# A change to a kernel

A Trainium2 kernel in raw Bass. Each change is traced through the code before it is run; then its result is given, and at the end why.

## The inputs

From the reference program:

~~~python
kernel_name = 'mk_seq_postln_d4_jaxref_r8_20bae8'
~~~

The reference program's inputs, by name, type and shape:

~~~text
L0_attn_x: float32 [4, 512, 128]
L0_attn_Wq: float32 [1024, 128]
L0_attn_Wk: float32 [1024, 128]
L0_attn_Wv: float32 [1024, 128]
L0_attn_Wa: float32 [1024, 128]
L0_attn_ba: float32 [1024]
L0_attn_Wb: float32 [16, 128]
L0_attn_bb: float32 [16]
L0_attn_Wg: float32 [1024, 128]
L0_attn_Wo: float32 [128, 1024]
L0_attn_qcw: float32 [1024, 1, 4]
L0_attn_qcb: float32 [1024]
L0_attn_kcw: float32 [1024, 1, 4]
L0_attn_kcb: float32 [1024]
L0_attn_vcw: float32 [1024, 1, 4]
L0_attn_vcb: float32 [1024]
L0_attn_ln_w: float32 [64]
L0_attn_ln_b: float32 [64]
L0_ffn_w1_w: float32 [512, 128]
L0_ffn_w1_s: float32 [512]
L0_ffn_w2_w: float32 [512, 128]
L0_ffn_w2_s: float32 [512]
L0_ffn_h1_w: float32 [512, 512]
L0_ffn_h1_s: float32 [512]
L0_ffn_h2_w: float32 [512, 512]
L0_ffn_h2_s: float32 [512]
L0_ffn_w3_w: float32 [128, 512]
L0_ffn_w3_s: float32 [128]
L1_attn_Wq: float32 [128, 128]
L1_attn_bq: float32 [128]
L1_attn_Wk: float32 [128, 128]
L1_attn_bk: float32 [128]
L1_attn_Wv: float32 [128, 128]
L1_attn_bv: float32 [128]
L1_attn_Wo: float32 [128, 128]
L1_attn_bo: float32 [128]
L1_attn_Wpk: float32 [128, 128]
L1_attn_bpk: float32 [128]
L1_attn_Wpq: float32 [128, 128]
L1_attn_bpq: float32 [128]
L1_attn_rel_emb: float32 [128, 128]
L1_ffn_t_emb: float32 [4, 128]
L1_ffn_sw1: float32 [128, 256]
L1_ffn_sb1: float32 [256]
L1_ffn_sw3: float32 [128, 256]
L1_ffn_sb3: float32 [256]
L1_ffn_sw2: float32 [256, 128]
L1_ffn_sb2: float32 [128]
L1_ffn_w1: float32 [8, 128, 128]
L1_ffn_b1: float32 [8, 128]
L1_ffn_w2: float32 [8, 128, 128]
L1_ffn_b2: float32 [8, 128]
L2_attn_time_maa_x: float32 [1, 1, 128]
L2_attn_time_maa_w: float32 [1, 1, 128]
L2_attn_time_maa_k: float32 [1, 1, 128]
L2_attn_time_maa_v: float32 [1, 1, 128]
L2_attn_time_maa_r: float32 [1, 1, 128]
L2_attn_time_maa_w1: float32 [128, 128]
L2_attn_time_maa_w2: float32 [4, 32, 128]
L2_attn_time_decay: float32 [1, 1, 128]
L2_attn_time_decay_w1: float32 [128, 64]
L2_attn_time_decay_w2: float32 [64, 128]
L2_attn_time_faaaa: float32 [8, 16]
L2_attn_W_r: float32 [128, 128]
L2_attn_W_k: float32 [128, 128]
L2_attn_W_v: float32 [128, 128]
L2_attn_W_o: float32 [128, 128]
L2_attn_ln_g: float32 [128]
L2_attn_ln_b: float32 [128]
L2_ffn_W: float32 [128, 128]
L2_ffn_b: float32 [128]
L2_ffn_V_r: float32 [128, 32]
L2_ffn_C: float32 [128, 32]
L3_attn_wq: float32 [128, 128]
L3_attn_wk: float32 [128, 128]
L3_attn_wv: float32 [128, 128]
L3_ffn_Ws1: float32 [128, 512]
L3_ffn_bs1: float32 [512]
L3_ffn_Ws2: float32 [256, 128]
L3_ffn_bs2: float32 [128]
L3_ffn_We1: float32 [12, 128, 768]
L3_ffn_be1: float32 [12, 768]
L3_ffn_We2: float32 [12, 384, 128]
L3_ffn_be2: float32 [12, 128]
L3_ffn_Wr: float32 [128, 12]
L3_ffn_br: float32 [12]
~~~

## The kernel

This version passes the check below. Parts that the changes do not touch are left out, as marked.

~~~python
import itertools
from contextlib import ExitStack
import numpy as np
import concourse.bass as bass
from concourse import mybir
F32 = mybir.dt.float32
BF16 = mybir.dt.bfloat16
ALU = mybir.AluOpType
ACT = mybir.ActivationFunctionType
AXX = mybir.AxisListType.X
P = 128
B, T = 4, 512
# ... lines 13 to 35 left out
    loaded = c.sem("start_loaded")
# ... lines 37 to 52 left out
def layernorm(c, loads):
# ... lines 54 to 59 left out
    with ExitStack() as ctx:
        D = c.sb(f"ln_D{base}", [P, B, T], ctx)
        Q = c.sb(f"ln_Q{base}", [P, B, T], ctx)
# ... lines 63 to 124 left out
def load_all(eng, sem, pairs):
    for dst, src in pairs:
        eng.dma_start(dst, src).then_inc(sem, 16)
    return 16 * len(pairs)
def ternary_ffn(c):
# ... lines 130 to 132 left out
    loaded, tiles = c.sem("tf_loaded"), c.sem("tf_tiles")
# ... lines 134 to 136 left out
    for b in range(B):
        for m in ORDER:
# ... lines 139 to 141 left out
            for side in range(2):
                tile["first", b, m, side] = len(tile) + 1
# ... lines 144 to 150 left out
    SPAN, ROW = 64, 256
    c.bands = [[c.nc.dram_tensor(f"da_bands{i}{j}", (UNITS * P * ROW,), F32, kind="Internal").ap() for j in range(2)] for i in range(2)]
    with ExitStack() as ctx:
# ... lines 154 to 163 left out
        pairs = [(w1[:, :], d["tf_w1"]), (w2[:, :], d["tf_w2"]), (s[:, :], d["tf_s"]), (h1[:, :, :], d["tf_h1"]),
                 (h2[:, :, :], d["tf_h2"]), (w3[:, :, :], d["tf_w3"])]
# ... lines 166 to 168 left out
        def _(eng):
            eng.wait_ge(loaded, 16 * len(pairs))
            blank = c.X[:, 0, PAD + T:PAD + T + SPAN].unsqueeze(1).to_broadcast([P, UNITS, SPAN])
            for pair in c.bands:
                for side, buf in enumerate(pair):
                    dst = bass.AP(buf.tensor, buf.offset + (ROW - SPAN) * side, [[ROW, P], [P * ROW, UNITS], [1, SPAN]])
# ... lines 175 to 177 left out
        def _(eng):
            def first(b, m):
                cols = slice(m * P, (m + 1) * P)
                for side, w in enumerate((w1, w2)):
                    eng.matmul(c.ps[:, 2 * m + side, :], w[:, cols], c.X[:, b, PAD:PAD + T], start=True, stop=True).then_inc(tiles, 1)
            def hidden(b, layer, w, hid, ks):
                for i, k in enumerate(ks):
# ... lines 185 to 209 left out
        def _(eng):
            eng.wait_ge(loaded, 16 * len(pairs))
            for b in range(B):
# ... lines 213 to 215 left out
                for layer, out in enumerate((H2, H3)):
# ... lines 217 to 237 left out
def hashed_ffn(c):
# ... lines 239 to 243 left out
    loaded, tiles, outs = c.sem("hf_loaded"), c.sem("hf_tiles"), c.sem("hf_outs")
    silus, gelus, gated = c.sem("hf_silus"), c.sem("hf_gelus"), c.sem("hf_gated")
    prepared, scaled, chain = c.sem("hf_prepared"), c.sem("hf_scaled"), c.sem("hf_chain")
    with ExitStack() as ctx:
# ... lines 248 to 259 left out
        pairs = [(sw1[:, :], d["hf_sw1"]), (sw3[:, :], d["hf_sw3"]), (sw2[:, :, :], d["hf_sw2"]), (w1[:, :, :], d["hf_w1"]),
                 (w2[:, :, :], d["hf_w2"]), (bias[:, :], d["hf_bias"])]
# ... lines 262 to 267 left out
        def _(eng):
            eng.wait_ge(loaded, 16 * len(pairs))
            for b in range(B):
                if b >= 2:
                    eng.wait_ge(gated, HS * (b - 1))
                for m in range(HS):
                    for k, w in enumerate((sw1, sw3)):
# ... lines 275 to 277 left out
            for r in range(E):
                for j, e in enumerate((first[r], second[r])):
# ... lines 280 to 294 left out
        def _(eng):
# ... lines 296 to 301 left out
            for r in range(E):
                for j, e in enumerate((first[r], second[r])):
# ... lines 304 to 338 left out
    loaded, merged, weight, tiles = c.sem("lf_loaded"), c.sem("lf_merged"), c.sem("lf_weight"), c.sem("lf_tiles")
# ... lines 340 to 345 left out
        pairs = [(W[:, :], d["lf_W"]), (V[:, :], d["lf_V"]), (C[:, :], d["lf_C"]), (bias[:, :], d["lf_b"])]
# ... lines 347 to 364 left out
def routed_ffn(c):
    d = c.dram
    E, HR, HS = 12, 3, 2
    NT = N // P
    TAU = 1.5
    SLOTS = (2 * N + E * (P - 1)) // P
# ... lines 371 to 379 left out
    with ExitStack() as ctx:
# ... lines 381 to 419 left out
        offset = c.sb("rf_offset", [P, SLOTS, 2 * HR], ctx)
# ... lines 421 to 432 left out
        pairs = [(Wr[:, :], d["rf_Wr"]), (br[:, :], d["rf_br"]), (order[:, :], d["rf_order"]), (marks[:, :], d["rf_marks"]),
                 (below[:, :], d["rf_below"]), (going_on[:, :], d["rf_going_on"]), (limits[:, :], d["rf_limits"]),
                 (numbers[:, :], d["rf_numbers"]), (experts[:, :], d["rf_experts"]),
                 (be2[:, :], d["rf_be2"]), (bias[:, :], d["rf_bias"]), (Ws1[:, :, :], d["rf_Ws1"]), (Ws2[:, :, :], d["rf_Ws2"])]
# ... lines 437 to 447 left out
        def _(eng):
            eng.wait_ge(s["scattered"], 16 * 2 * NT)
            for i, (first, last) in enumerate(FETCH):
# ... lines 451 to 454 left out
            for b in range(B):
                span = slice(b * 4, b * 4 + 4)
# ... lines 457 to 461 left out
        def _(eng):
# ... lines 463 to 468 left out
            for k in range(2):
                for t in range(NT):
                    eng.indirect_dma_start(slots, bass.IndirectOffsetOnAxis(rows[:, k, t:t + 1], 0), XT[:, k, t, :], None)\
                       .then_inc(s["scattered"], 16)
            for j in range(SLOTS):
                eng.wait_ge(s["fetched"], 16 * (j // 4 + 1))
                eng.wait_ge(s["kept"], j + 1)
                eng.indirect_dma_start(results, bass.IndirectOffsetOnAxis(XS[:, j, P:P + 1].bitcast(U32), 0), Y[:, j, :], None)\
# ... lines 477 to 479 left out
        def _(eng):
# ... lines 481 to 514 left out
            def second(j):
# ... lines 516 to 519 left out
                for m in range(HR):
                    mm = eng.matmul(ps[:, 6 + j % 2, 0:P], A[:, j % 2, m, :], We2[:, bass.ds(e * (HR * P) + m * P, P)],
# ... lines 522 to 568 left out
        def _(eng):
# ... lines 570 to 590 left out
            def gelu(j):
# ... lines 592 to 594 left out
                for m in range(HR):
                    ins = eng.activation(G[:, j % 2, m, :], ps[:, 2 + j % 2, m * P:(m + 1) * P], ACT.Gelu, bias=offset[:, j, HR + m:HR + m + 1])
# ... lines 597 to 605 left out
        def _(eng):
# ... lines 607 to 683 left out
            step(eng.tensor_reduce(offset[:, :, :], picked, AXX, ALU.add))
# ... lines 685 to 690 left out
            def bring(j):
# ... lines 692 to 694 left out
                eng.tensor_copy(W1[:, j % 2, :], We1[:, bass.ds(e * (2 * HR * P), 2 * HR * P)]).then_inc(s["brought"], 1)
# ... lines 696 to 700 left out
            for j in range(SLOTS):
# ... lines 702 to 705 left out
                for m in range(HR):
                    ins = eng.scalar_tensor_tensor(A[:, j % 2, m, :], ps[:, 4 + j % 2, m * P:(m + 1) * P], offset[:, j, m:m + 1], G[:, j % 2, m, :],
# ... lines 708 to 716 left out
def rwkv_attention(c):
# ... lines 718 to 720 left out
    BEHIND = 3
    loaded, chain = c.sem("rw_loaded"), c.sem("rw_chain")
# ... lines 723 to 725 left out
    with ExitStack() as ctx:
# ... lines 727 to 749 left out
        Q = c.sb("rw_Q", [P, 2, T], ctx)
        pairs = [(maa[:, :], d["rw_maa"]), (w1[:, :], d["rw_w1"]), (w2[:, :], d["rw_w2"]), (dw1[:, :], d["rw_dw1"]),
                 (dw2[:, :], d["rw_dw2"]), (Wrkv[:, :, :], d["rw_Wrkv"]), (Wo[:, :], d["rw_Wo"]),
                 (spread[:, :, :], d["rw_spread"]), (gather[:, :, :], d["rw_gather"]), (heads[:, :], d["rw_heads"])]
# ... lines 754 to 761 left out
        def _(eng):
# ... lines 763 to 783 left out
            def states(b):
                for j in range(HS + BEHIND):
# ... lines 786 to 789 left out
                    if j >= BEHIND:
                        k = j - BEHIND
# ... lines 792 to 935 left out
HEADS = 16
DH = P // HEADS
QUAD = 4
GROUPS = HEADS // QUAD
QT = T // P
UNITS = QT * QUAD
def rotary_attention(c):
    d = c.dram
    NITER = B * GROUPS
    SIDES, PARTS, ROWS = 2, 3, 64
# ... lines 946 to 956 left out
    SLOTS = ROWS // DH
# ... lines 958 to 960 left out
    with ExitStack() as ctx:
# ... lines 962 to 966 left out
        split = bf16("ra_split", [P, SIDES, PARTS, T], ctx)
# ... lines 968 to 971 left out
        shifts = bf16("ra_shifts", [UNITS, PARTS, P], ctx)
# ... lines 973 to 976 left out
        zero = bf16("ra_zero", [PARTS, QUAD * T], ctx)
        ps = c.ps
        packed_ones = 1.0019378662109375
        def packed_rows(tile):
            return tile[ROWS:, :, :, :].rearrange("p g h t -> p (g h t)").bitcast(F32)
# ... lines 982 to 994 left out
        REPEATED = ((0, 0, 3), (1, 3, 3), (2, 6, 2))
        CYCLED = ((0, 3), (3, 3), (6, 2))
# ... lines 997 to 1013 left out
        def _(eng):
# ... lines 1015 to 1019 left out
            def write_keys(b):
                eng.wait_ge(s["split"], b * SIDES + 2)
                for first, count in CYCLED:
                    eng.dma_start(parts[b % 2][1, first:first + count].rearrange("i p t -> p i t"),
                                  split[:, 1, 0:count, :]).then_inc(s["written"], 16)
            def pack(m):
# ... lines 1026 to 1028 left out
                eng.dma_start(QS[ROWS:ROWS + PARTS, g, :, :].rearrange("p h t -> p (h t)"), zero[:, :]).then_inc(s[f"packed{m % 3}"], 16)
                eng.wait_ge(s["written"], 16 * WRITES * (b + 1))
                for tile, side in ((QS, 0), (KS, 1)):
                    buf = parts[b % 2][side, 0]
                    src = bass.AP(buf.tensor, buf.offset + g * QUAD * T, [[HEADS * T, ROWS], [1, QUAD * T]])
                    eng.dma_start(tile[0:ROWS, g, :, :].rearrange("p h t -> p (h t)"), src).then_inc(s[f"packed{m % 3}"], 16)
            def shift_rows(m):
                g = m % GROUPS
                eng.wait_ge(s["parted"], m + 1)
                for part in range(PARTS):
                    dst = QS[ROWS + part:ROWS + part + 1, g, :, :].rearrange("p h (t q) -> p (h t) q", t=QT)
                    eng.dma_start(dst, shifts[:, part, :]).then_inc(s["shifts"], 16)
            write_queries(0)
            write_keys(0)
# ... lines 1043 to 1045 left out
            write_keys(1)
            shift_rows(0)
            for m in range(NITER):
# ... lines 1049 to 1053 left out
                if g == 0 and b and b + 1 < B:
                    write_queries(b + 1)
                    write_keys(b + 1)
            for m in range(NITER - 3, NITER):
                eng.wait_ge(s[f"packed{m % 3}"], 16 * PACKS * (m // 3 + 1))
            eng.wait_ge(s["shifts"], 16 * PARTS * NITER)
        @block.tensor
        def _(eng):
# ... lines 1062 to 1084 left out
            def turn(m):
                b, g = m // GROUPS, m % GROUPS
                eng.wait_ge(s["maxima"], UNITS * (m + 1))
                if m:
# ... lines 1089 to 1092 left out
                    elif g == 1 and b:
                        eng.wait_ge(s["divided"], divided(b - 1) + PIECES)
                    elif g == 2 and b + 1 < B:
                        eng.wait_ge(s["values"], COPIED * (b + 2))
                    elif g == 2:
                        eng.wait_ge(s["divided"], divided(b))
                    elif g == 3 and b + 2 < B:
# ... lines 1100 to 1104 left out
            def transposed(V):
                m, v = V // UNITS, V % UNITS
                g, k, h = m % GROUPS, v // QUAD, v % QUAD
                if v == 0:
                    eng.wait_ge(s["shifts"], 16 * PARTS * (m + 1))
# ... lines 1110 to 1113 left out
            def mix(m, k):
# ... lines 1115 to 1120 left out
                for h in range(QUAD):
                    rows = slice(32 * h, 32 * h + 32)
# ... lines 1123 to 1176 left out
        def _(eng):
# ... lines 1178 to 1185 left out
            def values(b):
# ... lines 1187 to 1189 left out
                src = ps[:, token_bank(b), :].rearrange("p (k g h c) -> p g k h c", k=QT, g=GROUPS, c=DH)
                for g in range(GROUPS):
                    at = 16 * (g % 2)
                    dst = V[:, b % 2, :, g, :].rearrange("p k (h c) -> p k h c", c=32)[:, :, :, at:at + DH]
                    eng.activation(dst, src[:, g, :, :, :], ACT.Copy).then_inc(s["values"], 1)
            def keep(m):
                eng.wait_ge(s["turned"], m + 1)
                if m:
                    eng.wait_ge(s["parted"], m)
                    eng.wait_ge(s["shifts"], 16 * PARTS * m)
# ... lines 1200 to 1275 left out
        def _(eng):
# ... lines 1277 to 1295 left out
            def invert(b, bank, i, pieces):
                cols = slice(i * T // pieces, (i + 1) * T // pieces)
# ... lines 1298 to 1340 left out
def relative_attention(c):
    d, nc = c.dram, c.nc
    SPAN, BAND = 64, 192
    ROW = SPAN + BAND
# ... lines 1345 to 1348 left out
    AHEAD, BEHIND, STAGES, RING = 5, 2, 3, 6
    LEAD = AHEAD * QUAD
    PARTS, BLOCKS, ROWS, FIXED, UPPER = 3, 8, 64, 96, 67
    QUERIES, KEYS = range(2)
    SIDES = 2
    SELECTED = 10
    JUMPED = SELECTED + 3
    TABLED = JUMPED + 4 + 4
    CLEARED, BLANKED = 9, 2
    CASTS, POOLED, SIDED, PROJECTED = 5, 7, 3, 4
    TABLE_PRODUCTS = 2
    names = ("loaded", "written", "packed0", "packed1", "wrote0", "wrote1", "wrote2", "windows0", "windows1", "projected", "ab", "cleared",
             "scores", "probs_t", "mixed", "wide_t", "placed", "tables", "sided", "maxima", "probs_v", "inverted",
             "normed", "added_up", "cast", "ab_copied", "exps", "probs_s", "wide_c", "pooled", "wide", "blanked")
    s = {n: c.sem("da_" + n) for n in names}
    scale = (DH * 3) ** -0.5
    Wq, Wk, Wv = range(3)
    PK, PQ = 2, 3
    parts = [nc.dram_tensor(f"da_parts{i}", (SIDES, GROUPS, BLOCKS * QUAD * DH, T), BF16, kind="Internal").ap() for i in range(2)]
    steps = [nc.dram_tensor(f"da_steps{i}", (2 * HEADS, PARTS, T), BF16, kind="Internal").ap() for i in range(2)]
    table_parts = nc.dram_tensor("da_table_parts", (2, BLOCKS, P, BAND), BF16, kind="Internal").ap()
    fixed_parts = nc.dram_tensor("da_fixed_parts", (HEADS, PARTS, BAND), BF16, kind="Internal").ap()
    def skewed(buf, t, half):
        first = (t * QUAD * P + half * 64) * ROW + SPAN
        return bass.AP(buf.tensor, buf.offset + first, [[ROW - 1, 64], [P * ROW, QUAD], [1, BAND]])
    def bf16(name, shape, ctx):
        return ctx.enter_context(nc.sbuf_tensor(name, shape, BF16))
    with ExitStack() as ctx:
# ... lines 1377 to 1381 left out
        heads = c.sb("da_heads", [P, HEADS], ctx)
# ... lines 1383 to 1386 left out
        pairs = [(Wp, d["da_Wp"]), (rel, d["da_rel"]), (bias[:, :], d["da_bias"]), (W[:, :, :], d["da_W"]), (heads[:, :], d["da_heads"]),
                 (bv[:, :], d["da_bv"]), (bo[:, :], d["da_bo"]), (place[:, :, :], d["da_place"])]
        AT = bf16("da_AT", [P, HEADS, BAND], ctx)
        Q = bf16("da_Q", [P, 2, GROUPS, QUAD, T], ctx)
        K = bf16("da_K", [P, GROUPS, QUAD, T], ctx)
        QL, QU = Q[:, 0, :, :, :], Q[:, 1, :, :, :]
# ... lines 1393 to 1395 left out
        def clear(eng, rows, value):
            eng.memset(rows.bitcast(F32), value).then_inc(s["cleared"], 1)
        def half_ones(eng, half):
            clear(eng, QL[FIXED:P, half * GROUPS // 2:(half + 1) * GROUPS // 2, :, :].rearrange("p g h t -> p (g h t)"), packed_ones)
        def relative_pool_blanks(eng):
            clear(eng, operand(K, ROWS, FIXED), packed_ones)
            clear(eng, operand(K, FIXED, P), 0.0)
            half_ones(eng, 0)
        def relative_vector_blanks(eng):
            clear(eng, operand(QU, ROWS, P), 0.0)
            clear(eng, AT[ROWS:, :, :].rearrange("p h x -> p (h x)"), 0.0)
# ... lines 1407 to 1409 left out
        chosen = c.sb("da_chosen", [P, HEADS], ctx)
        raised = c.sb("da_raised", [P, 2, 2, HEADS], ctx)
        jump = c.sb("da_jump", [2 * HEADS, 1], ctx)
        BT = bf16("da_BT", [P, HEADS, BAND], ctx)
        F = c.sb("da_F", [P, SIDES, T], ctx)
        split = bf16("da_split", [P, SIDES, PARTS, T], ctx)
        step_split = bf16("da_step_split", [2 * HEADS, PARTS, T], ctx)
        V = c.sb("da_V", [P, 2, QT, P + 24], ctx)
        AB = c.sb("da_AB", [P, STAGES, QUAD, 2, BAND], ctx)
# ... lines 1419 to 1427 left out
        step = IT[0:2 * HEADS, :]
        pkq = early[:, 512:768].rearrange("p (k x) -> p k x", k=2)
        tables = early[:, 768:1152].rearrange("p (k x) -> p k x", k=2)
        table_split = early[:, 1152:1728].bitcast(BF16).rearrange("p (k a x) -> p k a x", k=2, a=PARTS)
        fixed = early[0:HEADS, 2048:2240]
        fixed_split = early[0:HEADS, 2240:2528].bitcast(BF16).rearrange("p (a x) -> p a x", a=PARTS)
        REPEATED = ((0, 0, 3), (1, 3, 3), (2, 6, 2))
        CYCLED = ((0, 3), (3, 3), (6, 2))
        PACKS = 4
        BLOCK = QUAD * DH * T
        WRITES = len(REPEATED) + len(CYCLED)
        TABLE_WRITES, TABLE_PACKS = len(REPEATED) + len(CYCLED) + 1, 2 * GROUPS + 1
        READY = 16 * (len(pairs) + TABLE_WRITES + TABLE_PACKS + 1)
        MIX_BANK, AB_BANK, SIDE_BANK = 4, 6, 7
        ps = c.ps
        block = c.block(ctx)
        def where(U):
            m, u = U // UNITS, U % UNITS
            return m, u, m // GROUPS, m % GROUPS, u // QUAD, u % QUAD
        def score_bank(U):
            return (0, 1, 5)[U % 3]
        def band_bank(v):
            return MIX_BANK if v < LEAD and v % 2 else AB_BANK
        def projections(b, i):
            return TABLE_PRODUCTS + PROJECTED * b + i if b else (2, 3, 5, 6)[i - 1]
        def turned(U, first):
            at = slot(U) * WIDE + SPAN + first
            return across[:, at:at + P]
        def mixing(u):
            if u in (6, 7, 8):
                return 0, {6: (0,), 7: (1,), 8: (2, 3)}[u]
            if u < 5:
                return (u - 1) // QUAD - 1, ((u - 1) % QUAD,)
            return (u - 5) // QUAD, ((u - 5) % QUAD,)
        def slot(U):
            return U % (RING * QUAD)
        def written(m):
            return 16 * (WRITES * (m + 1) + m // GROUPS + 1)
        def doubled(m):
            return m + 1 + max(m - 2, 0)
        def widened(m):
            return min(m + 4, NITER) + m + 1
        def prepared_bank(b, i):
            return SIDE_BANK if b else (0, 1, 2, 3)[i]
        def wide_tile(t):
            return wide[:, t * QUAD:(t + 1) * QUAD, :].rearrange("p h c -> p (h c)")
        def copied(eng, U):
            eng.wait_ge(s["probs_s" if U % 2 else "probs_v"], U // 2 + 1)
        @block.sync
        def _(eng):
            def group(m, side):
                buf = parts[m // GROUPS % 2][side, m % GROUPS]
                return buf.tensor, buf.offset
            def write_queries(m):
                b, g = m // GROUPS, m % GROUPS
                eng.wait_ge(s["pooled"], POOLED * (b + 1))
                buf, at = group(m, QUERIES)
                rows = slice(g * QUAD * DH, (g + 1) * QUAD * DH)
                for part, first, times in REPEATED:
                    dst = bass.AP(buf, at + first * BLOCK, [[T, QUAD * DH], [BLOCK, times], [1, T]])
                    eng.dma_start(dst, split[rows, QUERIES, part, :].unsqueeze(1).to_broadcast([QUAD * DH, times, T])).then_inc(s["written"], 16)
            def write_keys(m):
                b, g = m // GROUPS, m % GROUPS
                eng.wait_ge(s["pooled"], POOLED * b + 6)
                buf, at = group(m, KEYS)
                rows = slice(g * QUAD * DH, (g + 1) * QUAD * DH)
                for first, count in CYCLED:
                    dst = bass.AP(buf, at + first * BLOCK, [[T, QUAD * DH], [BLOCK, count], [1, T]])
                    eng.dma_start(dst, split[rows, KEYS, 0:count, :]).then_inc(s["written"], 16)
                if g == 0:
                    eng.dma_start(steps[b % 2], step_split[:, :, :]).then_inc(s["written"], 16)
            def pack(m):
                b, g = m // GROUPS, m % GROUPS
                packed = s[f"packed{m % 2}"]
                if m >= GROUPS:
                    eng.wait_ge(s["scores"], UNITS * (m - GROUPS + 1))
                eng.wait_ge(s["written"], written(m))
                for tile, side in ((K, KEYS), (QL, QUERIES)):
                    buf, at = group(m, side)
                    eng.dma_start(tile[0:ROWS, g, :, :].rearrange("p h t -> p (h t)"), bass.AP(buf, at, [[QUAD * T, ROWS], [1, QUAD * T]]))\
                       .then_inc(packed, 16)
                src = steps[b % 2]
                for i, dst in enumerate((QU[ROWS:ROWS + PARTS, g, :, :], K[UPPER:UPPER + PARTS, g, :, :])):
# ... lines 1511 to 1537 stand in the diff
                for side in range(2):
                    buf = c.bands[M % 2][side]
                    dst = bass.AP(buf.tensor, buf.offset + t * QUAD * P * ROW + (0 if side else SPAN), [[ROW, P], [P * ROW, QUAD], [1, BAND]])
                    eng.dma_start(dst, AB[:, j % STAGES, :, side, :]).then_inc(s[f"wrote{j % STAGES}"], 16)
            def read_windows(j):
                m, t, first = j // QT, j % QT, slot(j * QUAD)
                eng.wait_ge(s[f"wrote{j % STAGES}"], 32 * (j // STAGES + 1))
                if j >= 2:
                    eng.wait_ge(s[f"windows{j % 2}"], 64 * (j // 2))
                if j >= RING:
                    used = (j - RING + 2) * QUAD
                    eng.wait_ge(s["scores"], used)
                    eng.wait_ge(s["maxima"], 2 * used)
                units = across[:, 0:RING * QUAD * WIDE].rearrange("p (u x) -> p u x", x=WIDE)[:, :, SPAN:]
                for dst, buf in ((window, c.bands[m % 2][0]), (units, c.bands[m % 2][1])):
                    for half in range(2):
                        eng.dma_start(dst[64 * half:64 * half + 64, first:first + QUAD, SPAN * half:SPAN * half + BAND], skewed(buf, t, half))\
# ... lines 1555 to 1571 stand in the diff
            pack(2)
            for j in range(LAST):
                m, t = j // QT, j % QT
                if j + AHEAD - BEHIND < LAST:
                    read_windows(j + AHEAD - BEHIND)
                if m + 3 < NITER:
                    if t == 0:
                        write_keys(m + 3)
                    if t == 1:
                        write_queries(m + 3)
                    if t == 2:
                        pack(m + 3)
                if j + AHEAD < LAST:
                    write_bands(j + AHEAD)
            for e in range(2):
                eng.wait_ge(s[f"windows{e}"], 64 * (LAST // 2))
        @block.tensor
        def _(eng):
            def prepared(b, i, w):
                bank = ps[:, prepared_bank(b, i), :]
                eng.matmul(bank, W[:, w, :], c.X[:, b, PAD:PAD + T], start=True, stop=True).then_inc(s["projected"], 1)
            def steps_up(b):
                if not b:
                    eng.wait_ge(s["tables"], SELECTED)
                eng.wait_ge(s["sided"], SIDED * b + 2)
                bank = ps[0:2 * HEADS, prepared_bank(b, 2), :]
                for side in (QUERIES, KEYS):
                    mm = eng.matmul(bank, raised[:, side, :, :].rearrange("p k h -> p (k h)"), F[:, side, :],
                                    start=side == QUERIES, stop=side == KEYS)
                mm.then_inc(s["projected"], 1)
            def tokens(b):
                for k in range(QT):
                    mm = eng.matmul(ps[:, prepared_bank(b, 3), k * P:(k + 1) * P], c.X[:, b, PAD + k * P:PAD + (k + 1) * P], W[:, Wv, :],
                                    start=True, stop=True)
                mm.then_inc(s["projected"], 1)
            def band(v):
                M, u = v // UNITS, v % UNITS
                g, t, h = M % GROUPS, u // QUAD, u % QUAD
                if u == 0:
                    eng.wait_ge(s[f"packed{M % 2}"], 16 * PACKS * (M // 2 + 1))
                at = slice(t * P, (t + 1) * P)
                if v >= 2:
                    eng.wait_ge(s["ab_copied"], v - 1 if v < LEAD else v)
                bank = band_bank(v)
                eng.matmul(ps[:, bank, 0:BAND], QL[:, g, h, at], AT[:, g * QUAD + h, :], start=True, stop=True)
                eng.matmul(ps[:, bank, BAND:2 * BAND], K[:, g, h, at], BT[:, g * QUAD + h, :], start=True, stop=True).then_inc(s["ab"], 1)
            def score(U):
                m, u, b, g, t, h = where(U)
                bank = ps[:, score_bank(U), :]
                lo, hi = ps[0:64, score_bank(U), :], ps[64:128, score_bank(U), :]
                first, edge, last = t * P, (t + 1) * P, (t + 1) * P + SPAN
                at, at_lo, at_hi = slice(first, edge), slice(first, first + 64), slice(first + 64, edge)
                if u == 0:
                    eng.wait_ge(s["wide"], doubled(m))
                if h == 0:
                    for j in {min(m * QT + t, m * QT + 2), min(m * QT + t + 1, m * QT + 3)}:
                        eng.wait_ge(s[f"windows{j % 2}"], 64 * (j // 2 + 1))
                if U >= 3:
                    eng.wait_ge(s["exps"], U - 2)
                eng.matmul(bank[:, 0:edge], QL[:, g, h, at], K[:, g, h, 0:edge], start=True, stop=False)
                if t < QT - 1:
                    eng.matmul(bank[:, last:], QU[:, g, h, at], K[:, g, h, last:], start=False, stop=False)
                    eng.matmul(lo[:, edge:last], QU[:, g, h, at_lo], K[:, g, h, edge:last], start=False, stop=False)
                    eng.matmul(hi[:, edge:last], QL[:, g, h, at_hi], K[:, g, h, edge:last], start=False, stop=False)
                    eng.matmul(bank[:, edge:edge + P], turned(U + QUAD, -SPAN), c.ident[:, :], start=False, stop=False, is_transpose=True)
                if t > 0:
                    eng.matmul(bank[:, first - P:first], turned(U - QUAD, SPAN + P), c.ident[:, :], start=False, stop=False, is_transpose=True)
                eng.matmul(bank[:, at], turned(U, SPAN), c.ident[:, :], start=False, stop=True, is_transpose=True).then_inc(s["scores"], 1)
            def turn(U):
                eng.wait_ge(s["exps"], U + 1)
                if U >= 2:
                    copied(eng, U - 2)
                for k in range(QT):
                    mm = eng.transpose(ps[:, 2 + U % 2, k * P:(k + 1) * P], E[:, U % 2, k * P:(k + 1) * P], c.ident[:, :])
                mm.then_inc(s["probs_t"], 1)
            def mix(S, blocks):
                m, t = S // QT, S % QT
                b, g = m // GROUPS, m % GROUPS
                if blocks[0] == 0:
                    if t == 0:
                        eng.wait_ge(s["sided"], SIDED * (b + 1))
                        if m:
                            eng.wait_ge(s["normed"], m)
                    copied(eng, S * QUAD + QUAD - 2)
                    copied(eng, S * QUAD + QUAD - 1)
                for k in blocks:
                    for h in range(QUAD):
                        first = (g * QUAD + h) * DH
                        mm = eng.matmul(ps[32 * h:32 * h + 32, MIX_BANK, t * P:(t + 1) * P], V[:, b % 2, k, first:first + 32],
                                        PT[:, S % 2, h, k * P:(k + 1) * P], start=k == 0, stop=k == QT - 1)
                if blocks[-1] == QT - 1:
                    mm.then_inc(s["mixed"], 1)
            def invert(m):
                eng.wait_ge(s["wide"], widened(m))
                if m:
                    eng.wait_ge(s["added_up"], m + 1)
                if m % GROUPS == 0 and m // GROUPS + 1 < B:
                    eng.wait_ge(s["sided"], SIDED * (m // GROUPS + 2))
                for t in range(QT):
                    mm = eng.transpose(ps[:, SIDE_BANK, t * P:(t + 1) * P], wide_tile(t), c.ident[:, :])
                mm.then_inc(s["wide_t"], 1)
            def put(m):
                eng.wait_ge(s["normed"], m + 1)
                eng.matmul(ps[:, SIDE_BANK, :], place[:, m % GROUPS, :], ON[:, :], start=True, stop=True).then_inc(s["placed"], 1)
            eng.wait_ge(s["loaded"], 16 * len(pairs))
            eng.matmul(ps[:, 5, 0:P], Wp[:, 0, :], rel[:, 0, :], start=True, stop=True)
            eng.matmul(ps[:, 5, P:2 * P], Wp[:, 1, :], rel[:, 1, :], start=True, stop=True).then_inc(s["projected"], 1)
            prepared(0, 0, Wq)
            prepared(0, 1, Wk)
            eng.wait_ge(s["tables"], SELECTED)
            eng.matmul(ps[0:HEADS, 6, 0:BAND], chosen[:, :], tables[:, 0, :], start=True, stop=True).then_inc(s["projected"], 1)
            steps_up(0)
            tokens(0)
            eng.wait_ge(s["loaded"], READY)
            eng.wait_ge(s["cleared"], CLEARED)
            for v in range(LEAD):
                band(v)
            eng.wait_ge(s["blanked"], BLANKED)
            score(0)
            score(1)
            for m in range(NITER + 1):
                b, g = m // GROUPS, m % GROUPS
                for u in range(UNITS):
                    U = m * UNITS + u
                    if m < NITER:
                        if U + 2 < TOTAL:
                            score(U + 2)
                        if U + LEAD < TOTAL:
                            band(U + LEAD)
                    if u != 5:
                        t, blocks = mixing(u)
                        if 0 <= m * QT + t < LAST:
                            mix(m * QT + t, blocks)
                    if m < NITER:
                        turn(U)
                    if m and u == 2:
                        invert(m - 1)
                    if m and u == 8:
                        put(m - 1)
                    if g == 0 and b + 1 < B and m < NITER:
                        if u == 11:
                            if m:
                                eng.wait_ge(s["added_up"], m + 1)
                            prepared(b + 1, 0, Wq)
                        if u == 12:
                            eng.wait_ge(s["sided"], SIDED * (b + 1) + 1)
                            prepared(b + 1, 1, Wk)
                        if u == 14:
                            steps_up(b + 1)
                    if g == 1 and b + 1 < B and u == 0:
                        eng.wait_ge(s["cast"], CASTS * (b + 1) + 3)
# ... lines 1723 to 1728 stand in the diff
                    eng.wait_ge(s["written"], written(GROUPS * b - 1))
                eng.activation(split[:, j, 0, :], F[:, j, :], ACT.Copy).then_inc(s["cast"], 1)
            def keep_steps(b):
                eng.wait_ge(s["projected"], projections(b, 3))
                src = ps[0:2 * HEADS, prepared_bank(b, 2), :]
                if b == 0:
                    eng.wait_ge(s["tables"], JUMPED)
                eng.activation(step, src, ACT.Identity, bias=jump[:, 0:1])
                eng.activation(step_split[:, 0, :], src, ACT.Identity, bias=jump[:, 0:1]).then_inc(s["cast"], 1)
            def middle(b, j, after):
                eng.wait_ge(s["pooled"], POOLED * b + after)
                eng.activation(split[:, j, 1, :], F[:, j, :], ACT.Copy).then_inc(s["cast"], 1)
            def band(v):
                j, h = v // QUAD, v % QUAD
                if h == 0 and j >= STAGES:
                    eng.wait_ge(s[f"wrote{j % STAGES}"], 32 * (j // STAGES))
                eng.wait_ge(s["ab"], v + 1)
                eng.activation(AB[:, j % STAGES, h, :, :], ps[:, band_bank(v), 0:2 * BAND].rearrange("p (k x) -> p k x", k=2), ACT.Copy)\
                   .then_inc(s["ab_copied"], 1)
            def exponential(U):
                m, u = U // UNITS, U % UNITS
                eng.wait_ge(s["maxima"], 2 * U + 2)
                if U >= 2:
                    eng.wait_ge(s["probs_t"], U - 1)
                if u == 0 and m >= 2:
                    eng.wait_ge(s["inverted"], m - 1)
                eng.activation(E[:, U % 2, :], ps[:, score_bank(U), :], ACT.Exp, bias=top[:, u:u + 1],
                               accum_out=total[:, m % 2, u:u + 1]).then_inc(s["exps"], 1)
            def copy(U):
                S, h = U // QUAD, U % QUAD
                eng.wait_ge(s["probs_t"], U + 1)
                if S >= 2:
                    eng.wait_ge(s["mixed"], S - 1)
                eng.activation(PT[:, S % 2, h, :], ps[:, 2 + U % 2, :], ACT.Copy).then_inc(s["probs_s"], 1)
            def keep(m):
                eng.wait_ge(s["wide_t"], m + 1)
                if m:
                    eng.wait_ge(s["normed"], m)
                eng.activation(IT[:, :], ps[:, SIDE_BANK, :], ACT.Copy).then_inc(s["wide_c"], 1)
            zeros = c.X[ROWS:FIXED, 0, PAD + T:PAD + T + SPAN].unsqueeze(1).to_broadcast([FIXED - ROWS, GROUPS * QUAD * T // (2 * SPAN), SPAN])
            eng.activation(operand(QL, ROWS, FIXED).bitcast(F32).rearrange("p (k x) -> p k x", x=SPAN), zeros, ACT.Copy).then_inc(s["cleared"], 1)
            for j in range(SIDES):
                high(0, j)
            keep_steps(0)
            middle(0, KEYS, 1)
            middle(0, QUERIES, 2)
            blank = c.X[:, 0, PAD + T:PAD + T + SPAN].unsqueeze(1).to_broadcast([P, RING * QUAD, SPAN])
            units = across[:, 0:RING * QUAD * WIDE].rearrange("p (u x) -> p u x", x=WIDE)
            eng.activation(units[:, :, 0:SPAN], blank, ACT.Copy)
            eng.activation(across[:, RING * QUAD * WIDE:], c.X[:, 0, PAD + T:PAD + T + SPAN], ACT.Copy)
            for half in range(2):
# ... lines 1780 to 1785 stand in the diff
                b, g = m // GROUPS, m % GROUPS
                for u in range(UNITS):
                    U = m * UNITS + u
                    if m < NITER:
                        exponential(U)
                        if U + LEAD < TOTAL:
                            band(U + LEAD)
                    if U and U % 2 == 0 and U <= TOTAL:
                        copy(U - 1)
                    if m and u == 3:
                        keep(m - 1)
                    if g == 0 and b + 1 < B and m < NITER:
                        if u in (13, 14):
                            high(b + 1, u - 13)
                        if u == 15:
                            keep_steps(b + 1)
                    if g == 1 and b + 1 < B and u < 2:
                        middle(b + 1, KEYS if u == 0 else QUERIES, u + 1)
        @block.gpsimd
        def _(eng):
            def less(b, j, cast):
                eng.wait_ge(s["cast"], CASTS * b + cast)
                eng.tensor_tensor(F[:, j, :], F[:, j, :], split[:, j, 0, :], ALU.subtract).then_inc(s["pooled"], 1)
            def last(b, j, cast):
                eng.wait_ge(s["cast"], CASTS * b + cast)
                eng.tensor_tensor(split[:, j, 2, :], F[:, j, :], split[:, j, 1, :], ALU.subtract).then_inc(s["pooled"], 1)
            def prepare(b):
                eng.wait_ge(s["projected"], projections(b, 3))
                less(b, KEYS, 2)
                less(b, QUERIES, 2)
                eng.wait_ge(s["cast"], CASTS * b + 3)
                eng.tensor_tensor(step, step, step_split[:, 0, :], ALU.subtract).then_inc(s["pooled"], 1)
                eng.wait_ge(s["pooled"], POOLED * b + 3)
                eng.tensor_copy(step_split[:, 1, :], step).then_inc(s["pooled"], 1)
                eng.wait_ge(s["pooled"], POOLED * b + 4)
                eng.tensor_tensor(step_split[:, 2, :], step, step_split[:, 1, :], ALU.subtract).then_inc(s["pooled"], 1)
            def complete(b):
                last(b, KEYS, 4)
                last(b, QUERIES, 5)
            def double(m):
                g = m % GROUPS
                eng.wait_ge(s[f"packed{m % 2}"], 16 * PACKS * (m // 2 + 1))
                eng.tensor_copy(QU[0:ROWS, g, :, :].rearrange("p h t -> p (h t)").bitcast(F32),
                                QL[0:ROWS, g, :, :].rearrange("p h t -> p (h t)").bitcast(F32)).then_inc(s["wide"], 1)
            prepare(0)
            complete(0)
            for m in range(3):
                double(m)
            for m in range(NITER):
                b, g = m // GROUPS, m % GROUPS
                if g == 0 and b + 1 < B:
                    prepare(b + 1)
                    complete(b + 1)
                if m + 3 < NITER:
                    double(m + 3)
                eng.wait_ge(s["inverted"], m + 1)
                if m:
                    eng.wait_ge(s["wide_t"], m)
                eng.tensor_copy(wide[:, :, :], inverse[:, :].unsqueeze(2).to_broadcast([P, UNITS, 32])).then_inc(s["wide"], 1)
        @block.vector
        def _(eng):
            count = [0]
            def table(ins):
                count[0] += 1
                ins.then_inc(s["tables"], 1)
            def settled():
                eng.wait_ge(s["tables"], count[0])
            def queries(b):
                eng.wait_ge(s["projected"], projections(b, 1))
                if b:
                    eng.wait_ge(s["pooled"], POOLED * b)
                eng.tensor_scalar(F[:, QUERIES, :], ps[:, prepared_bank(b, 0), :], ends[:, 0:1], scale, ALU.add, ALU.mult).then_inc(s["sided"], 1)
            def keys(b):
                eng.wait_ge(s["projected"], projections(b, 2))
                eng.tensor_scalar(F[:, KEYS, :], ps[:, prepared_bank(b, 1), :], bias[:, Wk:Wk + 1], None, ALU.add).then_inc(s["sided"], 1)
            def values(b):
                eng.wait_ge(s["projected"], projections(b, 4))
                if b >= 2:
                    eng.wait_ge(s["mixed"], QT * GROUPS * (b - 1))
                eng.tensor_tensor(V[:, b % 2, :, 0:P], ps[:, prepared_bank(b, 3), :].rearrange("p (k x) -> p k x", k=QT),
# ... lines 1866 to 1908 left out
            eng.memset(V[:, :, :, P:], 0.0).then_inc(s["cleared"], 1)
# ... lines 1910 to 1916 left out
            A_table, B_table = tables[:, 0, :], tables[:, 1, :]
# ... lines 1918 to 1920 left out
            table(eng.tensor_scalar(A_table[:, P:], pk_up.to_broadcast([P, BAND - P]), pk_low, None, ALU.subtract))
# ... lines 1922 to 1930 left out
            table(eng.tensor_copy(fixed[:, :], ps[0:HEADS, 6, 0:BAND]))
            settled()
            table(eng.tensor_copy(jump[0:HEADS, :], fixed[:, P:P + 1]))
            assert count[0] == JUMPED, count
            three(tables[:, :, :], lambda i: table_split[:, :, i, :])
            settled()
            three(fixed[:, :], lambda i: fixed_split[:, i, :])
            assert count[0] == TABLED, count
            clear(eng, BT[ROWS:, :, :].rearrange("p h x -> p (h x)"), 0.0)
# ... lines 1940 to 1966 left out
def delta_attention(c):
# ... lines 1968 to 1977 left out
    I = 32
# ... lines 1979 to 1991 left out
    with ExitStack() as ctx:
# ... lines 1993 to 2033 left out
        Q = c.sb("dl_Q", [P, CP * NP], ctx)
# ... lines 2035 to 2038 left out
        pairs = [(Wb[:, :, :], d["dl_Wb"]), (vec[:, :], d["dl_vec"]), (Wa[:, :], d["dl_Wa"])]
# ... lines 2040 to 2057 left out
        def columns_of(buf, n, first=0):
            return buf[:, :, bass.ds(n * CP + first, CP)] if not isinstance(n, int) else buf[:, :, n * CP + first:n * CP + first + CP]
        def half_of(buf, n, e):
            return buf[:, bass.ds(n * CP + e * CH, CH)] if not isinstance(n, int) else buf[:, n * CP + e * CH:n * CP + e * CH + CH]
# ... lines 2062 to 2087 left out
        def _(eng):
            def project(m, first, last, fresh):
                for i in range(first, last):
# ... lines 2091 to 2093 left out
                    for r in range(4 * half, 4 * half + 4):
                        out = ps[:, i % 2, (r % 4) * P:(r % 4 + 1) * P]
                        cols = slice(r * P, (r + 1) * P)
# ... lines 2097 to 2108 left out
            def key_products(pairs):
                for pair in pairs:
                    for h in range(2):
                        rows, w = slice(DK * h, DK * h + DK), pair % 2
# ... lines 2113 to 2115 left out
            def later_products(m):
                for e in range(2):
                    for g in range(GR):
                        for R in range(2):
                            for h in range(2):
                                rows, first = slice(DK * h, DK * h + DK), GP * g + GR * R
# ... lines 2122 to 2126 left out
            def middle(n, e):
# ... lines 2128 to 2135 left out
                for swap in range(2):
# ... lines 2137 to 2139 left out
                    for g in range(GR):
                        for R in range(2):
                            h = (R + swap) % 2
                            rows, cols, first = slice(DK * R, DK * R + DK), slice(DK * h, DK * h + DK), GP * g + GR * R
# ... lines 2144 to 2151 left out
            def start(e, r):
                for pair in (8 * g + 2 * r + k for g in range(GR) for k in range(2)):
                    for h in range(2):
                        rows, w = slice(DK * h, DK * h + DK), pair % 2
# ... lines 2156 to 2160 left out
            def boundary(n, e):
# ... lines 2162 to 2166 left out
                def update(g, k, h, r):
                    rows, cols = slice(32 * r, 32 * r + 32), slice(DK * h, DK * h + DK)
# ... lines 2169 to 2283 left out
        def _(eng):
            scale = float(DK) ** -0.5
            def evacuate(m, first, last):
                for i in range(first, last):
                    w, half = ORDER[i], i % 2
                    eng.wait_ge(s["proj"], m * PROJ + i + 1)
                    for r in range(4 * half, 4 * half + 4):
                        src = ps[:, i % 2, (r % 4) * P:(r % 4 + 1) * P].rearrange("p (b t) -> p b t", b=B)
                        if w == K:
                            dst = kc[:, :, r:NP:M, :].rearrange("p e b t -> p b e t")
                            src = src.rearrange("p b (e t) -> p b e t", e=2)
                        elif w == QQ:
# ... lines 2296 to 2298 left out
                        ins = eng.activation(dst, src, ACT.Sigmoid if w == A else ACT.Silu, bias=vec[:, w * M + r:w * M + r + 1])
                    ins.then_inc(s["evac"], 1)
            def scaled_keys(m):
                eng.wait_ge(s["evac"], m * PROJ + 6)
                for e in range(2):
                    span = slice(e * CH, (e + 1) * CH)
# ... lines 2305 to 2426 left out
        def _(eng):
            LINKS = 3 * SB - 1
            def gate_keys(m):
# ... lines 2430 to 2432 left out
                ahead = nbeta[:, bass.ds(m * CP, CP)] if not isinstance(m, int) else nbeta[:, m * CP:m * CP + CP]
                ahead = ahead.rearrange("p (b t) -> p b t", t=SB).unsqueeze(3).to_broadcast([P, CP // SB, SB, SB])
                eng.tensor_tensor(own, own, ahead, ALU.mult).then_inc(s["gt"], 1)
            def turn_decays(m, e):
                span = slice(e * CH, (e + 1) * CH)
                eng.wait_ge(s["evac"], m * PROJ + 2)
                eng.transpose(decays[:, :, :], aN[:, span, :]).then_inc(s["transposed"], 1)
            def turn_values(m, e):
                span = slice(e * CH, (e + 1) * CH)
# ... lines 2442 to 2455 left out
            def prepare_first(e):
                span = slice(e * CH, (e + 1) * CH)
# ... lines 2458 to 2467 left out
            def inputs(j, e, u, at):
                times = slice(u * CH, (u + 1) * CH)
# ... lines 2470 to 2510 left out
            def steps(n, e, u):
# ... lines 2512 to 2522 left out
                for t in range(SB):
# ... lines 2524 to 2528 left out
                    elif t == SB - 1:
                        eng.transpose(W[:, :, :].rearrange("p n t -> p t n"), Z.rearrange("p i t -> p t i")).then_inc(s["w"], 1)
                    at = e * CH + first
                    x, keys, seen = 2 * (at + t) + 1, slice(at, at + t + 1), mine[:, :, 0:t + 1]
# ... lines 2533 to 2535 left out
                    elif t < SB - 1:
# ... lines 2537 to 2632 left out
def placed_rows(w):
    w = np.asarray(w).reshape(GROUPS, QUAD, DH, -1)
    out = np.zeros((QUAD, 32, GROUPS, w.shape[3]), w.dtype)
    out[:, :DH] = w.transpose(1, 2, 0, 3)
    return out.reshape(P, GROUPS, -1)
def laid_out(a):
# ... lines 2639 to 2653 left out
    SLOTS = (2 * N + E * (P - 1)) // P
# ... lines 2655 to 2676 left out
    across = np.arange(P).reshape(HEADS, DH).T.ravel()
    wq, wk, wv = (g["L3_attn_" + n].T for n in ("wq", "wk", "wv"))
    o["ra_W"] = np.stack([wq[:, across], wq[:, across ^ 1], wk[:, across], wk[:, across ^ 1], wv], axis=1)
    inverse = (1.0 / np.float32(10000.0) ** (np.arange(0, DH, 2, dtype=np.float32) / np.float32(DH))).astype(np.float32)
    angle = np.outer(np.arange(T, dtype=np.float32), inverse).astype(np.float32)
    ch = across % DH
    cos, sin = np.cos(angle).T[ch // 2], np.sin(angle).T[ch // 2] * np.where(ch % 2, 1, -1)[:, None]
    o["ra_rope"] = np.stack([cos * DH ** -0.5, sin * DH ** -0.5, cos, sin], axis=1).astype(np.float32)
    place = np.zeros((P, 2, GROUPS // 2, P), np.float32)
    for g_, h, c_ in itertools.product(range(GROUPS), range(QUAD), range(DH)):
        row = 32 * h + 16 * (g_ % 2)
        place[row + c_, 0, g_ // 2, (g_ * QUAD + h) * DH + c_] = 1.0
        place[row + DH, 1, g_ // 2, (g_ * QUAD + h) * DH + c_] = 1.0
    o["ra_place"] = place
    D = "L1_attn_"
    grouped = np.arange(P).reshape(GROUPS, QUAD, DH).transpose(0, 2, 1).ravel()
# ... lines 2693 to 2696 left out
    o["da_heads"] = (grouped[:, None] // DH == np.arange(HEADS)).astype(np.float32)
# ... lines 2698 to 2745 left out
~~~

## The check

Each version is built for the chip and then run in the instruction-level simulator with its race detector on. The run must end, and the outputs must be finite and agree with the reference within bounds. A version can fail by a data race, a semaphore race, a deadlock, NaN or inf, wrong values, a read of memory that it has not written, or a refusal by the build. The simulator fills memory that was never written with NaN and refuses most reads of bytes that still belong to an earlier tile.

## Change 1, to the kernel above

~~~diff
--- before.py
+++ after.py
@@ -1511,27 +1511,15 @@
                     some = bass.AP(src.tensor, src.offset + (i * HEADS + g * QUAD) * PARTS * T, [[T, PARTS], [PARTS * T, QUAD], [1, T]])
                     eng.dma_start(dst, some).then_inc(packed, 16)
             def write_tables():
-                eng.wait_ge(s["tables"], TABLED)
+                eng.wait_ge(s["tables"], JUMPED + 4)
                 for first, count in CYCLED:
                     eng.dma_start(table_parts[0, first:first + count].rearrange("i p x -> p i x"), table_split[:, 0, 0:count, :])\
                        .then_inc(s["loaded"], 16)
                 for part, first, times in REPEATED:
                     eng.dma_start(table_parts[1, first:first + times].rearrange("i p x -> p i x"),
                                   table_split[:, 1, part, :].unsqueeze(1).to_broadcast([P, times, BAND])).then_inc(s["loaded"], 16)
+                eng.wait_ge(s["tables"], TABLED)
                 eng.dma_start(fixed_parts, fixed_split[:, :, :]).then_inc(s["loaded"], 16)
-            def pack_tables():
-                eng.wait_ge(s["loaded"], 16 * (len(pairs) + TABLE_WRITES))
-                for g in range(GROUPS):
-                    for side, tile in enumerate((AT, BT)):
-                        src = table_parts[side]
-                        src = bass.AP(src.tensor, src.offset + g * QUAD * DH * BAND, [[P * BAND, BLOCKS], [QUAD * BAND, DH], [1, QUAD * BAND]])
-                        heads_of = slice(g * QUAD, (g + 1) * QUAD)
-                        eng.dma_start(tile[0:ROWS, heads_of, :].rearrange("p h x -> p (h x)"), src).then_inc(s["loaded"], 16)
-                eng.wait_ge(s["cleared"], CLEARED)
-                src = bass.AP(fixed_parts.tensor, fixed_parts.offset, [[BAND, PARTS], [PARTS * BAND, HEADS], [1, BAND]])
-                eng.dma_start(AT[FIXED:FIXED + PARTS, :, :], src).then_inc(s["loaded"], 16)
-                eng.dma_start(QU[UPPER:UPPER + PARTS, :, :, :].rearrange("p g h t -> p (g h t)"),
-                              QL[FIXED:FIXED + PARTS, :, :, :].rearrange("p g h t -> p (g h t)")).then_inc(s["loaded"], 16)
             def write_bands(j):
                 M, t = j // QT, j % QT
                 eng.wait_ge(s["ab_copied"], (j + 1) * QUAD)
@@ -1555,17 +1543,16 @@
                            .then_inc(s[f"windows{j % 2}"], 16)
             write_tables()
             write_keys(0)
-            pack_tables()
             write_queries(0)
+            write_keys(1)
             pack(0)
-            write_keys(1)
             write_queries(1)
             for j in range(AHEAD):
                 write_bands(j)
                 if j == 0:
                     pack(1)
-                if j >= BEHIND:
-                    read_windows(j - BEHIND)
+                elif j <= AHEAD - BEHIND:
+                    read_windows(j - 1)
             write_keys(2)
             write_queries(2)
             eng.wait_ge(s["packed0"], 16 * PACKS)
@@ -1723,6 +1710,19 @@
                         tokens(b + 1)
         @block.scalar
         def _(eng):
+            def pack_tables():
+                eng.wait_ge(s["loaded"], 16 * (len(pairs) + TABLE_WRITES))
+                for g in range(GROUPS):
+                    for side, tile in enumerate((AT, BT)):
+                        src = table_parts[side]
+                        src = bass.AP(src.tensor, src.offset + g * QUAD * DH * BAND, [[P * BAND, BLOCKS], [QUAD * BAND, DH], [1, QUAD * BAND]])
+                        heads_of = slice(g * QUAD, (g + 1) * QUAD)
+                        eng.dma_start(tile[0:ROWS, heads_of, :].rearrange("p h x -> p (h x)"), src).then_inc(s["loaded"], 16)
+                eng.wait_ge(s["cleared"], CLEARED)
+                src = bass.AP(fixed_parts.tensor, fixed_parts.offset, [[BAND, PARTS], [PARTS * BAND, HEADS], [1, BAND]])
+                eng.dma_start(AT[FIXED:FIXED + PARTS, :, :], src).then_inc(s["loaded"], 16)
+                eng.dma_start(QU[UPPER:UPPER + PARTS, :, :, :].rearrange("p g h t -> p (g h t)"),
+                              QL[FIXED:FIXED + PARTS, :, :, :].rearrange("p g h t -> p (g h t)")).then_inc(s["loaded"], 16)
             def high(b, j):
                 eng.wait_ge(s["sided"], SIDED * b + j + 1)
                 if b and j == 0:
@@ -1780,6 +1780,7 @@
                 corner = units[64 - 64 * half:128 - 64 * half, :, SPAN + (P + SPAN) * half:2 * SPAN + (P + SPAN) * half]
                 eng.activation(corner, blank[64 - 64 * half:128 - 64 * half, :, :], ACT.Copy)\
                    .then_inc(s["blanked"], 1)
+            pack_tables()
             for v in range(LEAD):
                 band(v)
             for m in range(NITER + 1):
~~~

### Trace

1. The diff in order.
 - `write_tables`: first wait lowered from `TABLED` to `JUMPED + 4`; the `TABLED` wait moves in front of the `fixed_parts` write. Touches `tables`, `loaded`, `table_split`.
 - `pack_tables` leaves the sync engine.
 - Sync prologue: `write_keys(1)` moves before `pack(0)`; semaphore `written`.
 - Prologue window reads shift: `elif j <= AHEAD - BEHIND: read_windows(j - 1)`.
 - `pack_tables` is defined on scalar.
 - It is called on scalar after the `blanked` activations, before the first `band`.

2. Does `JUMPED + 4` cover `table_split`? `TABLED = JUMPED + 4 + 4`, and the two `three(...)` calls sit between the asserts `count[0] == JUMPED` and `== TABLED`. A `settled()` stands between them, so the fixed-table increments start only after the first four. The value JUMPED+4 has one meaning, and `fixed_split` is still read after `TABLED`. This hunk holds.

3. Can scalar's `pack_tables` deadlock? It waits for `loaded` at 16*(pairs+7), TABLE_WRITES being 3+3+1 = 7. Sync issues those seven at its start, after vector's `TABLED`. It then waits for `cleared` at 9; scalar's own clear is issued before the call, and vector's BT clear follows the tables. Sync's `write_keys(0)` needs `pooled` 6 and `write_queries(0)` needs 7; they depend on `keep_steps(0)` and both `middle` calls, which scalar issues before `pack_tables`. No cycle appears. Tensor's `READY` count of pairs+7+9+1 still adds up: 8 table packs, one fixed pack, one QL-to-QU copy.

4. What did sync lose with the move? Its wait on `cleared` stood before `pack(0)`, which writes `QU[64:67]` and `K[67:70]`, rows that the blanks memset. Sync still waits on `TABLED` (vector) and `pooled` 7 (gpsimd). If those memsets precede that work on their engines, order remains. The calls of `relative_pool_blanks` and `relative_vector_blanks` are in left-out lines, so this place is not decided.

5. Window reads. AHEAD=5, BEHIND=2. Old trips j=2,3,4 read 0,1,2; new trips j=1,2,3 read 0,1,2, and j=4 reads none. The main loop begins with `read_windows(3)` both ways. Read 0 waits `wrote0` 32, read 1 `wrote1` 32, read 2 `wrote2` 32 and `windows0` 64. Each writing DMA is already issued, and its bands come from scalar after the corners were blanked. Nothing is skipped or doubled.

6. The `written` count. `written(0)` = 16*(6*1+0+1) = 112. `write_keys(0)` issues 3 DMAs plus the `steps` DMA, or 4; `write_queries(0)` issues 3. Seven DMAs, 112: before the change this was everything issued when `pack(0)` waited.

7. Now the order is `write_keys(0)`, `write_queries(0)`, `write_keys(1)`, `pack(0)`. `write_keys(1)` has g=1 and adds 3 DMAs of +16, with a wait only on `pooled` 6, already met. Ten DMAs can raise `written` to 160 while `pack(0)` waits for 112. Could the queue order save it? The Trainium skill's page on DMA says completion is not FIFO per issuing engine, and that with two DMAs in flight sharing one semaphore a wait for a smaller total can pass on the later DMA's increments. So group 1's three key writes (48) can stand in for three of the first seven.

8. What follows from an early pass: `pack(0)` reads `parts[0]` for keys and queries of group 0 and `steps[0]` from DRAM. Their writers may still be running, since nothing else on sync waits for them. The same gap is therefore also a possible DRAM read-after-write race.

9. Other `written` waits. `pack(1)` waits `written(1)` = 16*13 = 208; issued by then 7+3+3 = 13, exact. `pack(2)` waits 304, with 19 issued, exact. In the main loop, m=0 issues keys 3, queries 3, then packs: `written(3)` = 400 = 25 DMAs, exact. At the end `pack(15)` waits 16*(96+3+1) = 1600, equal to 96+4 DMAs. Scalar's `high(1, 0)` waits 400, while group 4's writes are gated on casts after it. Only `pack(0)` has increments beyond its threshold in flight.

10. Forecast. The `written` wait in `pack(0)` can be met by different sets of increments, and this is built into the program order. The stale read of `parts` and `steps` is its consequence at the following DMAs. The wait comes first, so a semaphore race should be reported ahead of the data race.

Verdict before the run: it fails with a semaphore race (chance of passing: 6 in 100).

### Result

The version failed with a semaphore race.

~~~text
SemaphoreRace: SP (I-17969) waits for semaphore $154 da_written >= 112, which can be met by SP (I-17956) (incremented it to 16), SP (I-17957) (incremented it to 32), SP (I-17958) (incremented it to 48), SP (I-17959) (incremented it to 64), SP (I-17961) (incremented it to 80), SP (I-17962) (incremented it to 96), SP (I-17963) (incremented it to 112) and also by SP (I-17959) (incremented it to 64), SP (I-17961) (incremented it to 80), SP (I-17962) (incremented it to 96), SP (I-17963) (incremented it to 112), SP (I-17965) (incremented it to 128), SP (I-17966) (incremented it to 144), SP (I-17967) (incremented it to 160): on hardware the wait may pass after either.
~~~

## Trying a fix

Step 7 found this fault. In the message, I-17965 to I-17967 (`write_keys(1)`, up to 160) stand in for I-17956 to I-17958, the group 0 key writes, at I-17969, the `da_written >= 112` wait. Putting `pack(0)` first again orders those increments after its wait.

~~~diff
--- before.py
+++ after.py
@@ -1545,6 +1545,6 @@
             write_keys(0)
             write_queries(0)
+            pack(0)
             write_keys(1)
-            pack(0)
             write_queries(1)
             for j in range(AHEAD):
~~~

At `pack(0)` only seven increments are now issued, exactly 112, and the three of `write_keys(1)` follow the wait. `pack(1)` still has 13 for 208. The moved `pack_tables`, the split table wait and the earlier window reads all stay. The remaining risk is step 4: sync no longer waits for `cleared` before `pack(0)` writes `QU` and `K`. The printed gpsimd block holds no call of the blanks, so they likely run earlier. Chance of passing: 87 in 100.

The patched version passed the check.

The run confirms that the order of these two calls was the fault and that the rest of the change passes with it put right, though no run tested its parts one by one; the patched version was not run on a chip. The patch cures the fault. It gives up only the issue of `write_keys(1)` ahead of `pack(0)`. The forecast's word on where the blanks run is a guess at left-out lines.

## Why change 1 failed

An increment that a wait does not count is safe when it is ordered after that wait, or after the increments that the wait counted. Before the change, program order gave the first: sync issued `write_keys(1)` only once `pack(0)` had passed its wait.

In change 1 the three increments of `write_keys(1)` are ordered after neither. The message shows the two sets that can meet the wait, and the Trainium skill's page on DMA, which step 7 names, says that such a wait can pass before the earlier DMA has landed. A chip could be harmed too (not run): `pack(0)` could read `parts[0]` or `steps[0]` from DRAM before they are written.

The trace in hindsight. The forecast was right, and step 7 decided it. Step 8's stale DRAM read is the consequence of the same early pass, and the patched version does not have it. One clause of step 3 is false: it puts all seven table writes after `TABLED`, but the change issues six of them after `JUMPED + 4` and only the `fixed_parts` write after `TABLED`; its finding of no cycle does not depend on that. Step 4 rested on left-out lines: the calls of `relative_pool_blanks` and `relative_vector_blanks`. The patched version keeps every other part of the change, `pack_tables` on scalar among them, and passed, which settles that doubt and bears out the conclusions of steps 2, 3 and 5, for the check only.

To carry over. When DMA issues are moved ahead of a wait on a semaphore they share, count all increments that may be in flight at that wait: each one that the threshold does not count must be ordered after the wait, or after the increments that the wait counts.
